# A change to a kernel

A Trainium2 kernel in raw Bass. Each change is traced through the code before it is run; then its result is given, and at the end why.

## The inputs

From the reference program:

~~~python
kernel_name = 'mk_decoder_postln_d1_seqx_r4_93de76'
~~~

The reference program's inputs, by name, type and shape:

~~~text
x: float32 [8, 256, 512]
ctx_2048: float32 [8, 256, 512]
L0_attn_Wq: float32 [512, 512]
L0_attn_Wk: float32 [512, 512]
L0_attn_Wv: float32 [512, 512]
L0_attn_Wo: float32 [512, 512]
L0_attn_Wdown: float32 [32, 32]
L0_attn_Wup: float32 [32, 32]
L0_xattn_decay: float32 [1, 16, 1]
L0_ffn_gate_cp: float32 [8134]
L0_ffn_up_cp: float32 [8134]
L0_ffn_down_cp: float32 [8134]
~~~

## The kernel

This version passes the check below. Parts that the changes do not touch are left out, as marked.

~~~python
import numpy as np
import concourse.bass as bass
from concourse import mybir
from contextlib import ExitStack
F32 = mybir.dt.float32
F32R = mybir.dt.float32r
U8 = mybir.dt.uint8
I32 = mybir.dt.int32
ALU = mybir.AluOpType
ACT = mybir.ActivationFunctionType
AX = mybir.AxisListType
P = 128
B, T, D = 8, 256, 512
H, DH = 16, 32
NTOK = B * T
TT = T // P
KT = D // P
MT = H * DH // P
# ... lines 19 to 27 left out
NG = 8
GROUP = INTER // NG
# ... lines 30 to 42 left out
def spline_tables():
# ... lines 44 to 71 left out
    by_hidden = (perm.reshape(RT, P)[tile_.reshape(-1)].T, np.tile(c_.reshape(1, -1), (P, 1)),
# ... lines 73 to 136 left out
    top = ExitStack()
    def sem(name):
        return top.enter_context(nc.semaphore(name))
    def sb(name, shape, dt=F32, stack=top):
        return stack.enter_context(nc.sbuf_tensor(name, shape, dt))
    x_v = x_d.rearrange("b (t p) d -> p b t d", p=P)
    out_v = out_d.rearrange("b (t p) d -> p (b t) d", p=P)
    x2_d = nc.dram_tensor("x2", [P, NTOK // P, D], F32).ap()
    with top:
        program(nc, sem, sb, top, x_v, xT_d, ctxT_d, (wq_d, wkT_d, wvT_d, woT_d, diag_d), decay_d,
                (windows_d, coef_hidden_d, coef_out_d), (moments_d, makers_d, masks_d), x2_d, out_v)
def program(nc, sem, sb, top, x_v, xT_d, ctxT_d, weights_d, decay_d, spline_d, ffn_d, x2_d, out_v):
    wq_d, wkT_d, wvT_d, woT_d, diag_d = weights_d
    windows_d, coef_hidden_d, coef_out_d = spline_d
    moments_d, makers_d, masks_d = ffn_d
# ... lines 152 to 158 stand in the diff
    ident = sb("ident", [P, P])
    splD = [sb(f"spline_coef_T_{n}", [P, NG, GROUP], F32R) for n in ("gate", "up")]
    downD = sb("spline_coef_T_down", [P, JT, 2, D], F32R)
    half = sb("constants", [P, 3, BT])
    const = half[:, :, 0:TT]
    r1a = sb("residual_odd", [P, TT, D])
    rs1 = sb("recurrence_plus_one", [P, TT, D])
    st6, mv = sb("bn_stats", [P, 2, TT, 6]), sb("mean_var", [P, 2, TT, 2])
    ve, rstd, behind = sb("var_eps", [P, 2, TT]), sb("rstd", [P, 2, TT]), sb("behind", [P, 2])
    size, size1, scl, mu, q1, q2, keep, rkeep, e1, e2, e3 = (
        sb(n, [P, TT]) for n in "size size_one scale scaled_size q1 q2 keep rstd_kept eps1 eps2 eps3".split())
    mk_dn = [sb(f"makers_out{i}", [P, JT * P], F32R) for i in range(2)]
    ms_gu = [sb(f"masks_hidden{i}", [P, GROUP // 4], I32) for i in range(2)]
    ms_dn = [sb(f"masks_out{i}", [P, JT * D // 4], I32) for i in range(2)]
    wt = [sb(f"weights_now{i}", [P, GROUP]) for i in range(2)]
# ... lines 174 to 180 left out
    early, late = ExitStack(), ExitStack()
    mk_gu = [sb(f"makers_hidden{i}", [P, 2 * P], F32R, early) for i in range(2)]
    rows = sb("spline_coef_rows", [P, ENT * 16], F32, early)
    windows = sb("spline_windows", [P, 3, 4, ENT], F32, early)
    coefs = [sb(f"spline_coef_{n}", [P, 4, ENT, 4], F32, early) for n in ("hidden", "out")]
    sums = sb("spline_sum", [P, ENT, 4], F32, early)
    term = sb("spline_term", [P, 2, ENT, 4], F32, early)
    early.close()
# ... lines 189 to 193 left out
    wgt = {n: (sb(f"w{n}_hi", [P, KT, D], F32R, attn), sb(f"w{n}_lo", [P, KT, D], F32R, attn)) for n in "qkvo"}
    xT = sb("xT_hi_lo", [P, 2, 2, KT, T], F32R, attn)
    xin = sb("xin_T", [P, KT, T], F32, attn)
    probs = sb("probs", [P, HG, TT, T], F32, attn)
    probsT = sb("probsT", [P, HG, TT, T], F32, attn)
    yT = sb("yT_hi", [P, MT, T], F32R, attn), sb("yT_lo", [P, MT, T], F32R, attn)
    V = sb("V", [P, TT, D], F32, attn)
    rsT = sb("recurrence_T", [P, KT, T], F32, attn)
    cin = sb("ctx_squared_T", [P, KT, T], F32, attn)
    xres = sb("xres", [P, TT, D], F32, attn)
    qk = [sb(f"{n}_heads", [P, MT, T], F32, attn) for n in "qk"]
    y = sb("heads_out", [P, T], F32, attn)
# ... lines 206 to 208 left out
    Rb = sb("inverse_by_query", [P, T], F32, attn)
# ... lines 210 to 220 left out
    def x2_of(b):
        return rs1 if b == B - 1 else x2b
# ... lines 223 to 225 left out
    wo_in = coefs[1][:].rearrange("p q n e -> p (q n e)").rearrange("p (m d) -> p m d", m=MT)
    wq_in = rows[:].rearrange("p (m d) -> p m d", m=MT)
    names = ("xin xres ctx dec "
             "q k v s t r y rs o "
             "xh qh kh vc exp pta ra yh csq rs1 "
             "xl max ptv yv yl ylp rinv rwide scan r1 bn1 mv1 x1 t2 bn2 mv2 x2 "
             "size size1 scl ts keep rkeep "
             "ve1 rstd1 e1 e2 e3 ve2 rstd2 x2st "
             "diag diagc foldq foldo kwh kwl qwh qwl vwh vwl owh owl "
             "tabs tabo mul sum dhi dlo spl spc "
             "fres xt fxh fxl f fh fl w wa ws wh wl wld "
# ... lines 237 to 251 left out
    def wait(eng, name, value):
        attend(eng, s[name], value)
    def three(out, w, x, first, last):
        (wh, wl), (xh, xl) = w, x
        nc.tensor.matmul(out, wh, xh, start=first, stop=False)
        nc.tensor.matmul(out, wh, xl, start=False, stop=False)
        return nc.tensor.matmul(out, wl, xh, start=False, stop=last)
    def x_of(nb, k):
        return [xT[:, nb % 2, h, k, :] for h in range(2)]
    WARM = 14
    def pe_warm(pe):
        pe.wait_ge(s_ident, 1)
        for i in range(WARM):
            nc.tensor.matmul(bank[4][:, 0:P], ident[:], ident[:], start=True, stop=True)
    def pe_diagonals(pe):
        pe.wait_ge(s_diag, 16)
        nc.tensor.matmul(MI[:, 0:P], diag[:, 0, :], diag[:, 0, :], start=True, stop=True)
        inc(nc.tensor.matmul(MI[:, P:2 * P], diag[:, 1, :], diag[:, 0, :], start=True, stop=True), "diag")
    def pe_first_k(pe):
        for k in range(KT):
# ... lines 272 to 278 stand in the diff
            if k == 1:
                pe_diagonals(pe)
    def pe_fold_q(pe, k):
        if k == 0:
            pe.wait_ge(s["diagc"], 2)
        if k % 2 == 0:
            pe.wait_ge(s_wq[k // 2], 16)
        for m in range(MT):
            last = nc.tensor.matmul(bank[4 + k][:, m * P:(m + 1) * P], wq_in[:, m, k * P:(k + 1) * P], fold_by[:, 0, :],
                                    start=True, stop=True)
        inc(last, "foldq")
    def pe_first_q(pe):
# ... lines 291 to 300 stand in the diff
        return three(VB[t][:], [x[:, t * P:(t + 1) * P] for x in x_of(nb, k)], [w[:, k, :] for w in wgt["v"]],
                     k == 0, k == KT - 1)
    def pe_first_v(pe, k):
        pe.wait_ge(s["vwh"], k + 1)
        pe.wait_ge(s["vwl"], k + 1)
        for t in range(TT):
            if k == 0:
                pe.wait_ge(s["qwl"], t + 1)
            last = pe_v_part(0, t, k)
            if k == KT - 1:
                inc(last, "v")
    def pe_fold_o(pe, m):
        if m == 0:
            pe.wait_ge(s_wo, 16)
            pe.wait_ge(s["qwl"], 3)
        elif m == 3:
            pe.wait_ge(s["owl"], 1)
        else:
            pe.wait_ge(s["vc"], 2)
        inc(nc.tensor.matmul(FOLD_O[m][:], fold_by[:, 1, :], wo_in[:, m, :], start=True, stop=True), "foldo")
    def spline_tiles(n, i):
        if n < 2:
            return range(4 * i, 4 * i + 4)
        return range(i, 16, 4)
# ... lines 325 to 341 stand in the diff
            if i == 0:
                pe.wait_ge(s["dlo"], n + 1)
            for at, t in enumerate(spline_tiles(n, i)):
                last = nc.tensor.transpose(out[:, at * P:(at + 1) * P], rows[:, t * P:(t + 1) * P], ident[:])
            inc(last, "spl")
# ... lines 347 to 353 stand in the diff
        elif b >= 4:
            wait(pe, "ws", 4 * (b - 4) + i + 1)
    def pe_project(pe, n, out, nb, m, part=range(KT)):
        for k in part:
# ... lines 358 to 403 stand in the diff
        wait(pe, "ptv", 12 * b + 3 * m)
        for t in range(TT):
            for g in range(HG):
                at = slice(g * DH, (g + 1) * DH)
                last = nc.tensor.matmul(S[g][:, t * T:(t + 1) * T], qk[0][at, m, t * P:(t + 1) * P],
                                        qk[1][at, m, :], start=True, stop=True)
                if t == TT - 1:
                    inc(last, "s")
    def pe_t(pe, b, m):
        if b == m == 0:
            pe.wait_ge(s_ident, 1)
        for g in range(HG):
            pe.wait_ge(s["exp"], 32 * b + 8 * m + 2 * g + 2)
            for kt in range(TT):
                for t in range(TT):
                    last = nc.tensor.transpose(S[g][:, kt * T + t * P:kt * T + (t + 1) * P],
                                               probs[:, g, t, kt * P:(kt + 1) * P], ident[:])
            inc(last, "t")
    def pe_r(pe, b, m):
        pe.wait_ge(s["rwide"], 4 * b + m + 1)
        wait(pe, "yv", 4 * b + m)
        for t in range(TT):
            last = nc.tensor.transpose(MI[:, T + t * P:T + (t + 1) * P], rwide[:, t, :], ident[:])
        inc(last, "r")
    def pe_pv(pe, b, m):
        pe.wait_ge(s["ra"], 4 * b + m + 1)
        if m == 0:
            pe.wait_ge(s["vc"], 2 * b + 2)
        for kt in range(TT):
            for g in range(HG):
                if kt == 0 and g == 0:
                    pe.wait_ge(s["pta"], 4 * b + m + 1)
                elif kt == 0:
                    pe.wait_ge(s["ptv"], 12 * b + 3 * m + g)
                h = HG * m + g
                last = nc.tensor.matmul(MI[g * DH:(g + 1) * DH, 0:T], V[:, kt, h * DH:(h + 1) * DH],
                                        probsT[:, g, kt, :], start=kt == 0, stop=kt == TT - 1)
        inc(last, "y")
    def pe_rs(pe, b, t):
        pe.wait_ge(s["scan"], 4 * b + 4)
        if b == B - 1:
            out = S[2 + t]
            wait(pe, "ptv", 12 * B)
        else:
            out = RB[t]
            if t == 0:
                pe.wait_ge(s["kh"], 4 * b + 8)
                extra_done(pe, b, 3)
            else:
                pe.wait_ge(s["r1"], 2 * b + 1)
        for k in range(KT):
            last = nc.tensor.transpose(out[:, k * P:(k + 1) * P], rsT[:, k, t * P:(t + 1) * P], ident[:])
        inc(last, "rs")
    def o_bank(b, t):
        return S[t] if b == B - 1 else OB[t]
    def pe_o(pe, b, t):
        if b == B - 1:
            wait(pe, "pta", 4 * B)
            wait(pe, "ptv", 12 * B)
        else:
            pe.wait_ge(s["vc"], 2 * b + 3 + t)
        if b == 0 and t == 0:
            pe.wait_ge(s["owh"], MT)
            pe.wait_ge(s["owl"], MT)
        if t == 0:
            pe.wait_ge(s["yh"], 4 * b + 3)
            pe.wait_ge(s["ylp"], 3 * b + 3)
        for m in range(MT):
            if m == MT - 1 and t == 0:
                pe.wait_ge(s["yh"], 4 * b + 4)
                pe.wait_ge(s["yl"], b + 1)
            last = three(o_bank(b, t)[:], [v[:, m, t * P:(t + 1) * P] for v in yT], [w[:, m, :] for w in wgt["o"]],
                         m == 0, m == MT - 1)
        inc(last, "o")
    def pe_batch(pe, b):
        nb, proj, post = b + 1, b < B - 1, b > 0
        early, rest = range(0, 2), range(2, KT)
        if b == 0:
            pe_fold_o(pe, 0)
        else:
            pe_s(pe, b, 0)
            pe_o(pe, b - 1, 0)
            pe_o(pe, b - 1, 1)
        pe_t(pe, b, 0)
        if b == 0:
            pe_fold_o(pe, 1)
            pe_fold_o(pe, 2)
        if post:
            pe_rs(pe, b - 1, 0)
        pe_r(pe, b, 0)
        if post:
            pe_rs(pe, b - 1, 1)
        pe_extra(pe, b, 0)
        if b == 0:
# ... lines 498 to 556 stand in the diff
    def act_weight_hi(act, n, k):
        if n == "k":
            act.wait_ge(s_wk[k], 16)
            inc(nc.scalar.copy(wgt["k"][0][:, k, :], wk_in[:, k, :]), "kwh")
        elif n == "q":
            act.wait_ge(s["foldq"], k + 1)
            inc(nc.scalar.copy(wgt["q"][0][:, k, :], bank[4 + k][:]), "qwh")
        elif n == "v":
            act.wait_ge(s_wv[k // 2], 16)
            inc(nc.scalar.copy(wgt["v"][0][:, k, :], wv_in[:, k, :]), "vwh")
        else:
            act.wait_ge(s["foldo"], k + 1)
            inc(nc.scalar.copy(wgt["o"][0][:, k, :], FOLD_O[k][:]), "owh")
    def act_spline_hi(act, n):
        act.wait_ge(s["sum"], 4 * n + 4)
# ... lines 572 to 575 left out
    def act_qkh(act, nb, m, i, src=None):
        n = "qk"[i]
        act.wait_ge(s[n], 4 * nb + m + 1)
        wait(act, "s", 16 * nb - 12 + 4 * m)
        inc(nc.scalar.copy(qk[i][:, m, :], (src or (QB, KB)[i][m])[:, 0:T]), n + "h")
# ... lines 581 to 584 left out
    def act_exp(act, b, m):
        for g in range(HG):
            act.wait_ge(s["max"], 16 * b + 4 * m + g + 1)
            for t in range(TT):
                inc(nc.scalar.activation(probs[:, g, t, :], S[g][:, t * T:(t + 1) * T], ACT.Exp,
# ... lines 590 to 595 left out
    def act_heads(act, b, m):
# ... lines 597 to 600 left out
        inc(nc.scalar.copy(Rb[:], MI[:, T:2 * T]), "ra")
    def act_rs1(act, b):
        for t in range(TT):
            act.wait_ge(s["rs"], 2 * b + t + 1)
            wait(act, "t2", 2 * b)
            inc(nc.scalar.activation(rs1[:, t, :], (S[2 + t] if b == B - 1 else RB[t])[:], ACT.Copy, bias=1.0), "rs1")
# ... lines 607 to 611 left out
            act_job_hi(act, 4 * (b - 4) + i)
    def act_batch(act, b):
        nb, proj, post = b + 1, b < B - 1, b > 0
        act_exp(act, b, 0)
        act_extra_hi(act, b - 1, 3)
        if b == 0:
            act_v(act, 0, 0)
            act_v(act, 0, 1)
        act_heads(act, b, 0)
        if b == 0:
            for m in range(MT):
                act_weight_hi(act, "o", m)
        if post:
            act_rs1(act, b - 1)
        act_extra(act, b, 0)
# ... lines 627 to 656 stand in the diff
        act_extra_hi(act, b, 2)
        if not proj:
            nc.scalar.activation(silu_ready[:], nmax[:, 0, 0:1], ACT.Silu)
        act_heads(act, b, 3)
        if proj:
            act_extra(act, b, 3)
            act_v(act, nb, 0)
# ... lines 664 to 672 stand in the diff
            act_spline_hi(act, b)
    def dve_first_xl(dve, kp):
        dve.wait_ge(s["xh"], kp + 1)
        inc(nc.vector.tensor_tensor(xT[:, 0, 1, 2 * kp:2 * kp + 2, :], xin[:, 2 * kp:2 * kp + 2, :],
                                    xT[:, 0, 0, 2 * kp:2 * kp + 2, :].bitcast(F32), ALU.subtract), "xl")
    def dve_weight_lo(dve, n, k):
        hi, lo = (v[:, k, :] for v in wgt[n])
        dve.wait_ge(s[n + "wh"], k + 1)
        src = wk_in[:, k, :] if n == "k" else bank[4 + k][:] if n == "q" else FOLD_O[k][:]
        inc(nc.vector.tensor_tensor(lo, src, hi.bitcast(F32), ALU.subtract), n + "wl")
    def dve_extra(dve, b, i):
        if 1 <= b <= 3:
            n = b - 1
            dve.wait_ge(s["spl"], 4 * n + i + 1)
            o = splD[n][:, 2 * i:2 * i + 2, :].rearrange("p g k -> p (g k)") if n < 2 else downD[:, i // 2, i % 2, :]
            inc(nc.vector.tensor_copy(o, extra_bank(b, i)[:]), "spc")
        elif b >= 4:
            dve_job(dve, 4 * (b - 4) + i, extra_bank(b, i))
    def dve_y(dve, b, m):
# ... lines 692 to 697 left out
        inc(nc.vector.tensor_tensor(y[:], MI[:, 0:T], Rb[:], ALU.mult), "yv")
    def dve_yl(dve, b):
        dve.wait_ge(s["yh"], 4 * b + 4)
        inc(nc.vector.tensor_tensor(yT[1][:, MT - 1, :], y[:], yT[0][:, MT - 1, :].bitcast(F32), ALU.subtract), "yl")
    def dve_stats(dve, b, i):
        ready, r1 = ("r1", "ts")[i], r1_of(b)
        for t in range(TT):
            dve.wait_ge(s[ready], 2 * b + t + 1)
            inc(nc.vector.bn_stats(st6[:, i, t, :], r1[:, t, :]), f"bn{i + 1}")
# ... lines 707 to 719 left out
    def dve_r1(dve, b, t):
# ... lines 721 to 723 left out
        inc(nc.vector.tensor_tensor(r1_of(b)[:, t, :], o_bank(b, t)[:], xres[:, t, :], ALU.add), "r1")
# ... lines 725 to 740 left out
    def dve_batch(dve, b):
        proj, post = b < B - 1, b > 0
        dve_max(dve, b, 0)
        dve_extra(dve, b - 1, 3)
        if b >= 2:
            dve_stats(dve, b - 2, 1)
        if post:
            dve_r1(dve, b - 1, 0)
            dve_r1(dve, b - 1, 1)
        dve_inverse(dve, b, 0)
        dve_heads(dve, b, 0)
        if b == 0:
            for m in range(MT):
                dve_weight_lo(dve, "o", m)
        dve_y(dve, b, 0)
        dve_max(dve, b, 1)
        dve_extra(dve, b, 0)
        if post:
# ... lines 759 to 767 stand in the diff
        if not proj:
            dve_scan(dve, b, range(2))
        dve_inverse(dve, b, 2)
        dve_heads(dve, b, 2)
# ... lines 772 to 779 stand in the diff
        if post:
            dve_size(dve, b - 1)
        if not proj:
            dve_scan(dve, b, range(2, KT))
# ... lines 784 to 797 stand in the diff
            wait(dve, "rs", 2 * b)
        for k in part:
            inc(nc.vector.tensor_tensor_scan(rsT[:, k, :], dec[:, k:k + 1].to_broadcast([P, T]),
                                             cin[:, k, :], 0.0, ALU.mult, ALU.add), "scan")
    def pool_value_lo(pool, k):
        hi, lo = (v[:, k, :] for v in wgt["v"])
        pool.wait_ge(s["vwh"], k + 1)
        inc(nc.gpsimd.tensor_tensor(lo, wv_in[:, k, :], hi.bitcast(F32), ALU.subtract), "vwl")
# ... lines 806 to 812 stand in the diff
                                    xT[:, nb % 2, 0, at, :].bitcast(F32), ALU.subtract), "xl")
    def pool_csq(pool, b, kp):
        pool.wait_ge(s["ctx"], 16 * b + 16)
        part = cin[:, 2 * kp:2 * kp + 2, :]
        inc(nc.gpsimd.tensor_tensor(part, part, part, ALU.mult), "csq")
    def pool_yl(pool, b, m):
        pool.wait_ge(s["yh"], 4 * b + m + 1)
        inc(nc.gpsimd.tensor_tensor(yT[1][:, m, :], y[:], yT[0][:, m, :].bitcast(F32), ALU.subtract), "ylp")
    def pool_spline(pool, n, k):
        if n == k == 0:
            pool.wait_ge(s["tabs"], 32)
        if n == 2 and k == 0:
            pool.wait_ge(s["tabo"], 16)
        w = windows[:, n, k, :].rearrange("p (n o) -> p n o", o=1).to_broadcast([P, ENT, 4])
# ... lines 827 to 829 left out
        elif k >= 2:
# ... lines 831 to 850 left out
    def pool_times(pool, b):
        pool.wait_ge(s["rs1"], 2 * b + 2)
        for t in range(TT):
            pool.wait_ge(s["x1"], 2 * b + t + 1)
            v = r1_of(b)[:, t, :]
            inc(nc.gpsimd.tensor_tensor(v, v, rs1[:, t, :], ALU.mult), "t2")
# ... lines 857 to 885 left out
        wait(pool, "x2st", 16 * b)
        for t in range(TT):
            inc(nc.gpsimd.tensor_scalar(x2_of(b)[:, t, :], r1_of(b)[:, t, :], mv[:, 1, t, 0:1], rkeep[:, t:t + 1],
                                        ALU.subtract, ALU.mult), "x2")
    def pool_extra(pool, b, i):
        if b >= 4:
            pool_job_lo(pool, 4 * (b - 4) + i)
    def pool_batch(pool, b):
        post, spline = b > 0, b < 3
        if 1 <= b <= 3:
            pool_spline_lo(pool, b - 1)
        if b == 0:
            pool_x(pool, 1, 0)
            pool_x(pool, 1, 1)
# ... lines 900 to 908 stand in the diff
        pool_extra(pool, b, 0)
        if post:
            pool_norm1(pool, b - 1)
        if spline:
# ... lines 913 to 918 stand in the diff
            pool_spline(pool, b, 1)
            pool_spline(pool, b, 2)
        pool_yl(pool, b, 2)
        pool_extra(pool, b, 2)
        if spline:
            pool_spline(pool, b, 3)
        if post:
            pool_scaled(pool, b - 1)
    def sp_batch(sp, b):
        if b + 3 < B:
            sp.wait_ge(s["xl"], 2 * b + 6)
            inc(sp.dma_start(xin[:], xT_d[b + 3]), "xin", 16)
        elif b == B - 2:
            wait(sp, "xl", 2 * B)
            for t in range(2):
                sp_x2in(sp, 0, t)
        if b == B - 1:
            wait(sp, "r1", 2 * b)
# ... lines 937 to 943 left out
        wait(sp, "r1", 2 * b)
# ... lines 945 to 960 left out
    def pe_job(pe, i, out):
# ... lines 962 to 970 left out
        for piece, (w_, x_) in enumerate(by):
            last = nc.tensor.matmul(out[:, piece * GROUP:(piece + 1) * GROUP], w_, x_, start=True, stop=True)
        inc(last, "w")
# ... lines 974 to 980 left out
    def dve_job(dve, i, src):
# ... lines 982 to 990 left out
        inc(nc.vector.copy_predicated(wt[i % 2][:], m, src[:, GROUP:2 * GROUP]), "ws")
    def act_job_hi(act, i):
        act.wait_ge(s["ws"], i + 1)
        if i == 2 * NG + 6 * 2 * JT:
            wait(act, "r1", 2 * B)
# ... lines 996 to 1003 left out
            pool_makers(pool, i // 2 + 2, True)
    def dve_job_lo(dve, i):
        hi, lo = job_parts(i)
        dve.wait_ge(s["wh"], i + 1)
        inc(nc.vector.tensor_tensor(lo, wt[i % 2][:], hi.bitcast(F32), ALU.subtract), "wld")
    def pool_makers_out(pool, g):
        wait(pool, "ws", 2 * NG + 2 * JT * (g - 1))
        pool_makers(pool, g, False)
    def pool_makers(pool, g, hidden):
        if hidden:
            pool.dma_start(mk_gu[g % 2][:], makers_d[g][:, 0:2 * P]).then_inc(s_mkg[g % 2], 16)
            pool.dma_start(ms_gu[g % 2][:], masks_d[g][:, 0:GROUP // 4]).then_inc(s_msg[g % 2], 16)
        else:
            pool.dma_start(mk_dn[g % 2][:], makers_d[g][:, 2 * P:]).then_inc(s_mkd[g % 2], 16)
# ... lines 1018 to 1027 stand in the diff
            wait(pe, "fxl", BT * n + t)
        for k in range(KT):
            last = nc.tensor.transpose(out[:, k * P:(k + 1) * P], x2in[:, t % 2, k * P:(k + 1) * P], ident[:])
        inc(last, "xt")
# ... lines 1032 to 1038 stand in the diff
    def dve_x2l(dve, n, t, src):
        dve.wait_ge(s["fxh"], BT * n + t + 1)
        inc(nc.vector.tensor_tensor(x2T[:, 1, :, t * P:(t + 1) * P], src[:].rearrange("p (k t) -> p k t", k=KT),
                                    x2T[:, 0, :, t * P:(t + 1) * P].bitcast(F32), ALU.subtract), "fxl")
    def pe_features(pe, n, i, out):
# ... lines 1044 to 1053 stand in the diff
        for h in range(2):
            last = nc.tensor.matmul(out[:], moments[:, q, c, :], x2T[:, h, c, :], start=h == 0, stop=h == 1)
        inc(last, "f")
    def act_fh(act, n, i, src):
        q, c = divmod(i, CELLS)
        act.wait_ge(s["f"], NFT * n + i + 1)
        if q and c == 0:
            for gq in range(QUAD):
                act.wait_ge(s_feat[gq], 16 * CELLS * (n + 1))
        elif n and c == 0:
            for gq in range(QUAD):
                act.wait_ge(s_feat[QUAD + gq], 16 * CELLS * n)
        elif i == 0:
            act.wait_ge(s["spl"], 12)
            act.wait_ge(s["dlo"], 3)
        inc(nc.scalar.copy(by_cell[:, c, 0, :], src[:]), "fh")
    def dve_fl(dve, n, i, src):
        c = i % CELLS
        dve.wait_ge(s["fh"], NFT * n + i + 1)
        inc(nc.vector.tensor_tensor(by_cell[:, c, 1, :], src[:], by_cell[:, c, 0, :].bitcast(F32), ALU.subtract), "fl")
    def sp_features(sp, n, g, c):
        q, gq = divmod(g, QUAD)
        sp.wait_ge(s["fl"], NFT * n + CELLS * q + c + 1)
# ... lines 1077 to 1083 stand in the diff
        if t >= 2 or n:
            wait(sp, "xt", BT * n + t - 1)
        if t == 0:
            sp.wait_ge(s["x2st"], 32 * n + 32)
        sp.dma_start(x2in[:, t % 2, :], x2_d[:, BT * n + t, :]).then_inc(s_x2in[t % 2], 16)
    def pe_gate_up(pe, n, g, j):
        i = NG * n + g
        if j == 0:
            if n == g == 0:
                wait(pe, "wl", 2 * NG)
                wait(pe, "fl", CELLS)
            pe.wait_ge(s_feat[g], 16 * CELLS * (n + 1))
        for w, (bk, name) in enumerate(((G, "g"), (U, "u"))):
            wait(pe, "silu" if w == 0 else "hm", JT * i + j)
            o = slice(j * P, (j + 1) * P)
            inc(three(bk[:], (splD[w][:, g, o], w_lo[w][:, g, o]), [feat[:, g, h, :] for h in range(2)], True, True), name)
# ... lines 1100 to 1103 left out
    def pe_down(pe, step, t):
# ... lines 1105 to 1112 left out
        if g == 0 and n == 0:
            wait(pe, "r1", 2 * B)
            wait(pe, "rs1", 2 * B)
        elif g == 0:
            wait(pe, "add", BT * (n - 1) + t + 1)
        for j in range(JT):
            last = three(Dn[t][:], [hid[:, g % 2, h, j, t * P:(t + 1) * P] for h in range(2)], [dn[g][:, h, j, :] for h in range(2)],
                         g == 0 and j == 0, g == NG - 1 and j == JT - 1)
        if g == NG - 1:
            inc(last, "d")
        elif t == BT - 1:
            inc(last, "hused")
# ... lines 1125 to 1127 left out
    def pe_turn(pe, n, g, at):
        if n == 0 and (g, at) in OWN:
            pe_features(pe, 0, OWN[g, at], F)
        elif (g, at) in AHEAD and n < NB - 1:
            i = AHEAD[g, at]
            if i < BT:
                pe_xt(pe, n + 1, i, F)
            else:
                pe_features(pe, n + 1, i - BT, F)
    def act_turn(act, n, g, at):
        if n == 0 and (g, at) in OWN:
            act_fh(act, 0, OWN[g, at], F)
        elif (g, at) in AHEAD and n < NB - 1:
            i = AHEAD[g, at]
            if i < BT:
                act_x2h(act, n + 1, i, F)
            else:
                act_fh(act, n + 1, i - BT, F)
    def dve_turn(dve, n, g, at):
        if n == 0 and (g, at) in OWN:
            dve_fl(dve, 0, OWN[g, at], F)
        elif (g, at) in AHEAD and n < NB - 1:
            i = AHEAD[g, at]
            if i < BT:
                dve_x2l(dve, n + 1, i, F)
            else:
                dve_fl(dve, n + 1, i - BT, F)
# ... lines 1155 to 1157 left out
    def pe_fill(pe, n, g, k):
        i = job_of(n, g, k)
        if i is not None:
            wait(pe, "ws", i)
# ... lines 1162 to 1199 left out
    def act_hh(act, n, g, j):
        i = NG * n + g
        act.wait_ge(s["hm"], JT * i + j + 1)
        if j == 0:
            if g >= 2:
                wait(act, "hused", (NG - 1) * n + g - 1)
            elif g == 1:
# ... lines 1207 to 1260 left out
    def dve_step(dve, n, g):
# ... lines 1262 to 1290 left out
        if n == 0:
            if g == 0:
                dve_stats(dve, B - 1, 0)
            elif g == 2:
                dve_size(dve, B - 1)
            elif g == 3:
                dve_stats(dve, B - 1, 1)
        elif g == 1:
            for t in range(BT):
                dve_out_stats(dve, n - 1, t)
        elif g == 2:
            dve_out_aggr(dve, n - 1)
        elif g == 3:
# ... lines 1304 to 1317 left out
        else:
            wait(pool, "out", 16 * BT * n)
        inc(pool.dma_start(res[:], x2_d[:, BT * n:BT * n + BT, :]), "fres", 16)
    with nc.Block() as block:
        @block.tensor
        def _(pe):
            pe_warm(pe)
            pe_first_k(pe)
            for k in range(KT):
                pe_fold_q(pe, k)
            pe_first_q(pe)
            pe_first_v(pe, 0)
            pe_first_v(pe, 1)
            pe_s(pe, 0, 0)
            pe_first_v(pe, 2)
# ... lines 1333 to 1341 stand in the diff
            pe.wait_ge(s["ws"], 2 * NG + 1)
            pe_job(pe, 2 * NG + 1, X)
            pe_o(pe, B - 1, 1)
            pe.wait_ge(s["ws"], 2 * NG + 2)
            pe_job(pe, 2 * NG + 2, X)
            for n in range(NB):
                for g in range(NG):
                    pe_step(pe, n, g)
            for t in range(BT):
                pe_down(pe, (NB - 1, NG - 1), t)
        @block.scalar
        def _(act):
            for kp in range(2):
                act.dma_start(xin[:, 2 * kp:2 * kp + 2, :], xT_d[0][:, 2 * kp:2 * kp + 2, :]).then_inc(s_xin0[kp], 16)
            act_first_xh(act, 0)
            act_weight_hi(act, "k", 0)
            act_weight_hi(act, "k", 1)
            act_first_xh(act, 1)
            act_weight_hi(act, "k", 2)
            act_weight_hi(act, "k", 3)
# ... lines 1362 to 1379 stand in the diff
                act_job_hi(act, i)
            for n in range(NB):
                for g in range(NG):
                    act_step(act, n, g)
        @block.vector
        def _(dve):
            dve_first_xl(dve, 0)
            dve_weight_lo(dve, "k", 0)
            dve_weight_lo(dve, "k", 1)
            dve_first_xl(dve, 1)
            dve_weight_lo(dve, "k", 2)
            dve_weight_lo(dve, "k", 3)
            for k in range(KT):
                dve_weight_lo(dve, "q", k)
# ... lines 1394 to 1400 stand in the diff
            dve_r1(dve, B - 1, 1)
            dve_job(dve, 2 * NG + 2, X)
            for n in range(NB):
                for g in range(NG):
                    dve_step(dve, n, g)
            for t in range(BT):
                dve_add(dve, NB - 1, t)
                dve_out_stats(dve, NB - 1, t)
                dve.wait_ge(s["bn"], BT * (NB - 1) + t + 1)
                inc(nc.vector.bn_aggr(fmv[:, t, :], fst6[:, t, :]), "mv")
                if t:
                    dve_out(dve, NB - 1, t - 1)
            dve_out(dve, NB - 1, BT - 1)
        @block.gpsimd
# ... lines 1415 to 1459 left out
        def _(sp):
# ... lines 1461 to 1470 left out
            sp.wait_ge(s["xl"], 2)
# ... lines 1472 to 1476 left out
            sp.wait_ge(s["xl"], 4)
            inc(sp.dma_start(xin[:], xT_d[2]), "xin", 16)
            sp.wait_ge(s["foldo"], MT)
# ... lines 1480 to 1508 left out
def kernel(**inputs):
# ... lines 1510 to 1514 left out
    def by_feature(v):
        return v.transpose(0, 2, 1).reshape(B, KT, P, T).transpose(0, 2, 1, 3)
# ... lines 1517 to 1523 left out
    arrays = {"x": x, "xT": by_feature(x), "ctxT": by_feature(ctx), "Wq": by_row(wq), "WkT": by_row(wk.T),
              "WvT": by_row(wv.T), "WoT": by_row(wo.T),
              "diagonals": np.stack([diagonal(wdown.T), diagonal(wup)], 1),
              "decay": np.repeat(decay.reshape(KT, HG), DH, 1).T,
# ... lines 1528 to 1531 left out
    args.append(nc.dram_tensor("out_x", (B, T, D), F32, kind="ExternalOutput").ap())
# ... lines 1533 to 1535 left out
~~~

## The check

Each version is built for the chip and then run in the instruction-level simulator with its race detector on. The run must end, and the outputs must be finite and agree with the reference within bounds. A version can fail by a data race, a semaphore race, a deadlock, NaN or inf, wrong values, a read of memory that it has not written, or a refusal by the build. The simulator fills memory that was never written with NaN and refuses most reads of bytes that still belong to an earlier tile.

## Change 1, to the kernel above

~~~diff
--- before.py
+++ after.py
@@ -152,7 +152,7 @@
     bank = [top.enter_context(nc.psum_tensor(f"bank{i}", [P, 512], F32)) for i in range(8)]
     S, MI = bank[0:4], bank[7]
     A_, B_, C_ = bank[4:7]
-    QB, KB = (C_, B_, B_, A_), (A_, C_, C_, B_)
+    QB, KB = (B_, A_, C_, B_), (C_, B_, A_, C_)
     VB, OB, RB = (A_, B_), (A_, B_), (C_, A_)
     FOLD_O, XB = (C_, B_, A_, C_), (B_, A_, C_, C_)
     Dn, G, U, F, X = bank[0:4], bank[4], bank[5], bank[6], bank[7]
@@ -272,7 +272,7 @@
             pe.wait_ge(s["kwh"], k + 1)
             pe.wait_ge(s["kwl"], k + 1)
             pe.wait_ge(s["xl"], k // 2 + 1)
-            for m in range(MT):
+            for m in range(2):
                 last = three(bank[m][:, 0:T], [w[:, k, m * P:(m + 1) * P] for w in wgt["k"]], x_of(0, k), k == 0, k == KT - 1)
                 if k == KT - 1:
                     inc(last, "k")
@@ -291,10 +291,8 @@
         for k in range(KT):
             pe.wait_ge(s["qwh"], k + 1)
             pe.wait_ge(s["qwl"], k + 1)
-            for m in range(MT):
-                if k == 0:
-                    pe.wait_ge(s["kh"], m + 1)
-                last = three(bank[m][:, 0:T], [w[:, k, m * P:(m + 1) * P] for w in wgt["q"]], x_of(0, k), k == 0, k == KT - 1)
+            for m in range(2):
+                last = three(bank[2 + m][:, 0:T], [w[:, k, m * P:(m + 1) * P] for w in wgt["q"]], x_of(0, k), k == 0, k == KT - 1)
                 if k == KT - 1:
                     inc(last, "q")
     def pe_v_part(nb, t, k):
@@ -325,17 +323,14 @@
     def pe_extra(pe, b, i):
         if b == 0:
             return
-        nb = b + 1
         if i == 0:
             wait(pe, "r1", 2 * b)
-        elif b == B - 1:
-            wait(pe, "fl" if i == 3 else "fxl", 1 if i == 3 else 2 * i - 1)
         elif i == 1:
-            pe.wait_ge(s["kh"], 4 * nb + 1)
-        else:
-            pe.wait_ge(s["kh"], 4 * nb + 3)
-            if i == 3:
-                extra_done(pe, b, 2)
+            pe.wait_ge(s["kh"], 4 * b + 3)
+        elif i == 2 and b < B - 1:
+            pe.wait_ge(s["kh"], 4 * b + 5)
+        else:
+            extra_done(pe, b, i - 1)
         out = extra_bank(b, i)
         if b <= 3:
             n = b - 1
@@ -347,7 +342,7 @@
         else:
             pe_job(pe, 4 * (b - 4) + i, out)
     def extra_bank(b, i):
-        return (B_, C_, B_, C_)[i] if b == B - 1 else XB[i]
+        return A_ if b == B - 1 and i else XB[i]
     def extra_done(pe, b, i):
         if 1 <= b <= 3:
             wait(pe, "spc", 4 * (b - 1) + i + 1)
@@ -358,46 +353,47 @@
             last = three(out[:, 0:T], [w[:, k, m * P:(m + 1) * P] for w in wgt[n]], x_of(nb, k), k == 0, k == KT - 1)
             if k == KT - 1:
                 inc(last, n)
-    def pe_q(pe, nb, m):
+    def pe_q(pe, b, m):
         if m == 0:
-            pe.wait_ge(s["xh"], 2 * nb + 2)
-            pe.wait_ge(s["xl"], 2 * nb + 2)
+            pe.wait_ge(s["xh"], 2 * b + 2)
+            pe.wait_ge(s["xl"], 2 * b + 2)
+            wait(pe, "qh", 4 * b)
+        elif m == 1:
+            wait(pe, "kh", 4 * b - 1)
+            extra_done(pe, b - 1, 1)
+        elif m == 2:
             pe.wait_ge(s["owl"], 4)
-            wait(pe, "rs1", 2 * nb - 3)
-        elif m == 1:
+            wait(pe, "rs1", 2 * b - 1)
+        else:
             pe.wait_ge(s["owl"], 2)
-            wait(pe, "r1", 2 * nb - 2)
-            extra_done(pe, nb - 1, 0)
+            wait(pe, "r1", 2 * b)
+            extra_done(pe, b, 0)
+        pe_project(pe, "q", QB[m], b, m)
+    def pe_k(pe, b, m, part=range(KT)):
+        if m == 0:
+            wait(pe, "kh", 4 * b)
         elif m == 2:
-            pe.wait_ge(s["qh"], 4 * nb + 2)
-        else:
-            pe.wait_ge(s["kh"], 4 * nb + 1)
-            extra_done(pe, nb - 1, 1)
-        pe_project(pe, "q", QB[m], nb, m)
-    def pe_k(pe, nb, m, part=range(KT)):
-        if m == 0:
-            pe.wait_ge(s["owl"], 4)
-            wait(pe, "rs1", 2 * nb - 2)
-        elif m == 2:
-            pe.wait_ge(s["kh"], 4 * nb + 2)
+            pe.wait_ge(s["owl"], 3)
+            wait(pe, "rs1", 2 * b)
         elif 0 in part:
-            wait(pe, "qh", 4 * nb + m)
-        pe_project(pe, "k", KB[m], nb, m, part)
+            wait(pe, "qh", 4 * b + m)
+        pe_project(pe, "k", KB[m], b, m, part)
     def pe_v0(pe, nb):
-        pe.wait_ge(s["qh"], 4 * nb + 4)
+        pe.wait_ge(s["qh"], 4 * nb + 2)
         for k in range(KT):
             last = pe_v_part(nb, 0, k)
         inc(last, "v")
     def pe_v1(pe, nb, part):
         if 0 in part:
-            pe.wait_ge(s["kh"], 4 * nb + 4)
+            pe.wait_ge(s["kh"], 4 * nb + 2)
         for k in part:
             last = pe_v_part(nb, 1, k)
             if k == KT - 1:
                 inc(last, "v")
     def pe_s(pe, b, m):
         if b == m == 0:
-            pe.wait_ge(s["qh"], 4)
+            pe.wait_ge(s["kh"], 2)
+            pe.wait_ge(s["qh"], 2)
         pe.wait_ge(s["qh"], 4 * b + m + 1)
         pe.wait_ge(s["kh"], 4 * b + m + 1)
         wait(pe, "pta", 4 * b + m)
@@ -498,59 +494,46 @@
             pe_fold_o(pe, 3)
         pe_pv(pe, b, 0)
         pe_s(pe, b, 1)
+        pe_q(pe, b, 2)
+        pe_k(pe, b, 2)
+        pe_q(pe, b, 3)
+        pe_t(pe, b, 1)
+        pe_k(pe, b, 3, early)
+        pe_r(pe, b, 1)
+        pe_k(pe, b, 3, rest)
+        pe_extra(pe, b, 1)
+        pe_pv(pe, b, 1)
+        pe_s(pe, b, 2)
         if proj:
             pe_q(pe, nb, 0)
             pe_k(pe, nb, 0)
             pe_q(pe, nb, 1)
         else:
-            pe_xt(pe, 0, 0, C_)
-            pe_xt(pe, 0, 1, A_)
-        pe_t(pe, b, 1)
+            pe_xt(pe, 0, 0, B_)
+            pe_xt(pe, 0, 1, C_)
+        pe_t(pe, b, 2)
         if proj:
             pe_k(pe, nb, 1, early)
-        pe_r(pe, b, 1)
+        pe_r(pe, b, 2)
         if proj:
             pe_k(pe, nb, 1, rest)
-            pe_extra(pe, b, 1)
-        pe_pv(pe, b, 1)
-        if not proj:
-            pe_extra(pe, b, 1)
-        pe_s(pe, b, 2)
-        if proj:
-            pe_q(pe, nb, 2)
-            pe_k(pe, nb, 2)
-            pe_q(pe, nb, 3)
-        else:
-            pe_xt(pe, 0, 2, B_)
-            pe_xt(pe, 0, 3, A_)
-        pe_t(pe, b, 2)
-        if proj:
-            pe_k(pe, nb, 3, early)
-        pe_r(pe, b, 2)
-        if proj:
-            pe_k(pe, nb, 3, rest)
-            pe_extra(pe, b, 2)
+        pe_extra(pe, b, 2)
         pe_pv(pe, b, 2)
-        if not proj:
-            pe_extra(pe, b, 2)
         pe_s(pe, b, 3)
         if proj:
             pe_v0(pe, nb)
             pe_v1(pe, nb, range(0, 2))
         else:
-            pe_features(pe, 0, 0, C_)
-            pe_features(pe, 0, 1, A_)
-            pe_features(pe, 0, 2, B_)
+            pe_xt(pe, 0, 2, B_)
+            pe_xt(pe, 0, 3, C_)
         pe_t(pe, b, 3)
         if proj:
             pe_v1(pe, nb, range(2, 3))
         pe_r(pe, b, 3)
         if proj:
             pe_v1(pe, nb, range(3, 4))
-            pe_extra(pe, b, 3)
+        pe_extra(pe, b, 3)
         pe_pv(pe, b, 3)
-        if not proj:
-            pe_extra(pe, b, 3)
     def act_first_xh(act, kp):
         act.wait_ge(s_xin0[kp], 16)
         inc(nc.scalar.copy(xT[:, 0, 0, 2 * kp:2 * kp + 2, :], xin[:, 2 * kp:2 * kp + 2, :]), "xh")
@@ -627,30 +610,25 @@
         act_yh(act, b, 0)
         act_exp(act, b, 1)
         act_extra_hi(act, b, 0)
-        if proj:
-            act_qkh(act, nb, 0, 0)
+        act_qkh(act, b, 2, 0)
         act_heads(act, b, 1)
-        if proj:
-            act_qkh(act, nb, 0, 1)
-            act_qkh(act, nb, 1, 0)
-            act_qkh(act, nb, 1, 1)
-        else:
-            act_x2h(act, 0, 0, C_)
-            act_x2h(act, 0, 1, A_)
+        act_qkh(act, b, 2, 1)
+        act_qkh(act, b, 3, 0)
+        act_qkh(act, b, 3, 1)
         act_extra(act, b, 1)
         act_yh(act, b, 1)
         act_exp(act, b, 2)
         act_extra_hi(act, b, 1)
         if proj:
-            act_qkh(act, nb, 2, 0)
+            act_qkh(act, nb, 0, 0)
         act_heads(act, b, 2)
         if proj:
-            act_qkh(act, nb, 2, 1)
-            act_qkh(act, nb, 3, 0)
-            act_qkh(act, nb, 3, 1)
-        else:
-            act_x2h(act, 0, 2, B_)
-            act_x2h(act, 0, 3, A_)
+            act_qkh(act, nb, 0, 1)
+            act_qkh(act, nb, 1, 0)
+            act_qkh(act, nb, 1, 1)
+        else:
+            act_x2h(act, 0, 0, B_)
+            act_x2h(act, 0, 1, C_)
         act_extra(act, b, 2)
         act_yh(act, b, 2)
         act_exp(act, b, 3)
@@ -664,9 +642,8 @@
             act_yh(act, b, 3)
             act_v(act, nb, 1)
         else:
-            act_fh(act, 0, 0, C_)
-            act_fh(act, 0, 1, A_)
-            act_fh(act, 0, 2, B_)
+            act_x2h(act, 0, 2, B_)
+            act_x2h(act, 0, 3, C_)
             act_yh(act, b, 3)
             act_extra(act, b, 3)
         if b < 3:
@@ -759,9 +736,6 @@
             dve_stats(dve, b - 1, 0)
         dve_inverse(dve, b, 1)
         dve_heads(dve, b, 1)
-        if not proj:
-            dve_x2l(dve, 0, 0, C_)
-            dve_x2l(dve, 0, 1, A_)
         dve_y(dve, b, 1)
         dve_max(dve, b, 2)
         dve_extra(dve, b, 1)
@@ -772,8 +746,8 @@
         if proj:
             dve_scan(dve, b, range(KT))
         else:
-            dve_x2l(dve, 0, 2, B_)
-            dve_x2l(dve, 0, 3, A_)
+            dve_x2l(dve, 0, 0, B_)
+            dve_x2l(dve, 0, 1, C_)
         dve_y(dve, b, 2)
         dve_max(dve, b, 3)
         dve_extra(dve, b, 2)
@@ -784,14 +758,12 @@
         dve_inverse(dve, b, 3)
         dve_heads(dve, b, 3)
         if not proj:
-            dve_fl(dve, 0, 0, C_)
+            dve_x2l(dve, 0, 2, B_)
+            dve_x2l(dve, 0, 3, C_)
         dve_y(dve, b, 3)
         dve_yl(dve, b)
         if not proj:
-            dve_fl(dve, 0, 1, A_)
-            dve_fl(dve, 0, 2, B_)
             dve_extra(dve, b, 3)
-            dve_fl(dve, 0, 3, A_)
     def dve_scan(dve, b, part):
         if 0 in part:
             dve.wait_ge(s["csq"], 2 * b + 2)
@@ -806,7 +778,7 @@
     def pool_x(pool, nb, kp):
         at = slice(2 * kp, 2 * kp + 2)
         wait(pool, "xin", 16 * nb)
-        wait(pool, "v", 2 * nb - 2)
+        wait(pool, "k", 4 * nb - 4)
         inc(nc.gpsimd.tensor_copy(xT[:, nb % 2, 0, at, :], xin[:, at, :]), "xh")
         pool.wait_ge(s["xh"], 2 * nb + kp + 1)
         inc(nc.gpsimd.tensor_tensor(xT[:, nb % 2, 1, at, :], xin[:, at, :],
@@ -900,9 +872,6 @@
         if b >= 2:
             pool_norm2(pool, b - 2)
         pool_extra(pool, b - 1, 3)
-        if b + 2 < B:
-            pool_x(pool, b + 2, 0)
-            pool_x(pool, b + 2, 1)
         pool_yl(pool, b, 0)
         pool_csq(pool, b, 0)
         pool_csq(pool, b, 1)
@@ -913,6 +882,9 @@
             pool_spline(pool, b, 0)
         pool_yl(pool, b, 1)
         pool_extra(pool, b, 1)
+        if b + 2 < B:
+            pool_x(pool, b + 2, 0)
+            pool_x(pool, b + 2, 1)
         if post:
             pool_times(pool, b - 1)
         if spline:
@@ -1018,10 +990,10 @@
             pool.dma_start(ms_dn[g % 2][:], masks_d[g][:, GROUP // 4:]).then_inc(s_msd[g % 2], 16)
     def pe_xt(pe, n, t, out):
         pe.wait_ge(s_x2in[t % 2], 16 * (2 * n + t // 2 + 1))
-        if n == 0 and t == 2:
-            wait(pe, "ws", 4 * (B - 1 - 4) + 1)
+        if n == 0 and t == 0:
+            wait(pe, "qh", 4 * B)
         elif n == 0:
-            wait(pe, "rs1" if t < 2 else "fxl", 2 * B - 2 if t < 2 else 2)
+            wait(pe, "kh" if t == 1 else "fxl", 4 * B if t == 1 else t - 1)
         elif t == 0:
             wait(pe, "fl", NFT * n)
         else:
@@ -1032,7 +1004,7 @@
     def act_x2h(act, n, t, src):
         act.wait_ge(s["xt"], BT * n + t + 1)
         if n == 0:
-            wait(act, "v", 2 * B)
+            wait(act, "k", 4 * B)
         else:
             wait(act, "f", NFT * n)
         inc(nc.scalar.copy(x2T[:, 0, :, t * P:(t + 1) * P], src[:].rearrange("p (k t) -> p k t", k=KT)), "fxh")
@@ -1044,10 +1016,8 @@
         if i == 0:
             pe.wait_ge(s["fxl"], BT * n + BT)
             pe.wait_ge(s["moments"], 16)
-        if n == 0 and i in (0, 2):
-            wait(pe, "ws", 4 * (B - 1 - 4) + 2 + i // 2)
-        elif n == 0 and i == 3:
-            pe.wait_ge(s["fl"], 2)
+        if n == 0 and i in (2, 3):
+            wait(pe, "ws" if i == 2 else "fl", 2 * NG if i == 2 else 1)
         elif i > 1 or n:
             wait(pe, "fl", NFT * n + i)
         q, c = divmod(i, CELLS)
@@ -1077,7 +1047,7 @@
         if n:
             wait(sp, "u", JT * (NG * (n - 1) + g + 1))
         elif g == c == 0:
-            wait(sp, "v", 2 * B)
+            wait(sp, "k", 4 * B)
         sp.dma_start(feat[c * SLOTS:(c + 1) * SLOTS, g, :, :].bitcast(F32),
                      by_cell[gq * SLOTS:(gq + 1) * SLOTS, c, :, :].bitcast(F32)).then_inc(s_feat[g], 16)
     def sp_x2in(sp, n, t):
@@ -1333,9 +1303,12 @@
             pe_first_v(pe, 3)
             for b in range(B):
                 pe_batch(pe, b)
+            pe_features(pe, 0, 0, B_)
+            pe_features(pe, 0, 1, C_)
             pe_rs(pe, B - 1, 0)
             pe_rs(pe, B - 1, 1)
-            pe_features(pe, 0, 3, A_)
+            pe_features(pe, 0, 2, A_)
+            pe_features(pe, 0, 3, B_)
             pe.wait_ge(s["yv"], 4 * B)
             pe_job(pe, 2 * NG, X)
             pe_o(pe, B - 1, 0)
@@ -1362,18 +1335,21 @@
             act.wait_ge(s["diag"], 1)
             inc(nc.scalar.mul(fold_by[:, 0, :], MI[:, 0:P], float(DH) ** -0.5), "diagc")
             inc(nc.scalar.copy(fold_by[:, 1, :], MI[:, P:2 * P]), "diagc")
-            for m in range(MT):
+            for m in range(2):
                 act_qkh(act, 0, m, 1, bank[m])
             for k in range(KT):
                 act_weight_hi(act, "q", k)
             for k in range(KT):
                 act_weight_hi(act, "v", k)
-            for m in range(MT):
-                act_qkh(act, 0, m, 0, bank[m])
+            for m in range(2):
+                act_qkh(act, 0, m, 0, bank[2 + m])
             for b in range(B):
                 act_batch(act, b)
+            act_fh(act, 0, 0, B_)
+            act_fh(act, 0, 1, C_)
             act_rs1(act, B - 1)
-            act_fh(act, 0, 3, A_)
+            act_fh(act, 0, 2, A_)
+            act_fh(act, 0, 3, B_)
             act_job_hi(act, 2 * NG - 1)
             for i in range(2 * NG, AHEAD_JOBS):
                 act_job(act, i, X)
@@ -1394,7 +1370,11 @@
             dve.wait_ge(s["dec"], 16)
             for b in range(B):
                 dve_batch(dve, b)
+            dve_fl(dve, 0, 0, B_)
+            dve_fl(dve, 0, 1, C_)
             dve_stats(dve, B - 2, 1)
+            dve_fl(dve, 0, 2, A_)
+            dve_fl(dve, 0, 3, B_)
             dve_job(dve, 2 * NG, X)
             dve_r1(dve, B - 1, 0)
             dve_job(dve, 2 * NG + 1, X)
~~~

### Trace

1. Hunks in order.
- Bank table: QB becomes (B_, A_, C_, B_), KB becomes (C_, B_, A_, C_). VB, OB, RB, FOLD_O and XB stay.
- pe_first_k, pe_first_q: only m=0,1, k into bank0 and bank1, q into bank2 and bank3, and the `kh` wait inside is removed.
- pe_extra, extra_bank: new waits on kh, and A_ for i of 1 to 3 in the last batch.
- pe_q, pe_k, pe_v0, pe_v1: new waits on qh, kh, rs1, r1, owl, and the argument becomes b.
- pe_s: first call waits kh 2 and qh 2.
- pe_batch: m=2,3 of the current b follow pe_s(b,1), and m=0,1 of nb follow pe_s(b,2). The xt transposes shift, and the features leave for the tail.
- act_batch, dve_batch: matching order.
- pool_x: waits k instead of v and is moved later in pool_batch.
- pe_xt, act_x2h, pe_features, sp_features: new waits.
- Main blocks: features 0 to 3 in the tail, prologue copies for m<2.

2. Prologue. Does the q projection overwrite k values not yet copied? k lies in bank0 and bank1, q in bank2 and bank3, so the dropped `kh` wait guarded a reuse that is gone. pe_s(0,0) writes all of S = bank[0:4]. `pe.wait_ge(s["kh"], 2)` and `pe.wait_ge(s["qh"], 2)` cover all four copies, because ACT increments kh twice (`for m in range(2): act_qkh(act, 0, m, 1, bank[m])`) and qh twice.

3. Batch 0 on PE. fold_o(0) goes to C_, 1 to B_, 2 to A_, 3 to C_. q(0,2) goes to C_ after owl 4, k(0,2) to A_ after owl 3, q(0,3) to B_ after owl 2. k(0,3) to C_ waits `qh` 4*0+3 = 3, the copy of q(0,2). These reuses are ordered. pe_s(0,2) waits qh 3 and kh 3, whose projections stand before it on PE. q(1,0) to B_ waits qh 4, k(1,0) to C_ waits kh 4, q(1,1) to A_ waits kh 3, k(1,1) to B_ waits qh 5. v0 to A_ waits qh 6 and v1 to B_ waits kh 6. Each names the copy of the bank's last holder.

4. Counts at the end of batch 0. ACT issues act_qkh for k in the order (0,0), (0,1), then k2 and k3 of b=0, then k0 and k1 of nb=1. That is kh = 2+2+2 = 6, and qh = 6 likewise. Under the old code all four of nb=1 were done here, which gave kh = 8. Does any unchanged line still rely on 8?

5. xT slot. pool_x(2) overwrites slot 0, last read by k(0,3) after q(0,3). `wait(pool, "k", 4 * nb - 4)` is k >= 4, met by k(0,3), and the v reads of batch 0 came earlier on PE. The slot is safe. pool_x(2) stands after pool_csq(0) and pool_yl(0,1), whose producers do not need xT of batch 2. The `ctx` loads on SP are in lines left out, so nothing more can be said about them.

6. qk buffers. act_qkh for (1,0) waits s >= 16-12 = 4, the four increments of pe_s(0,0). For (1,2) it waits 12, that is pe_s(0,2). Both are already behind on PE, so neither blocks.

7. Batch 1 on PE, b=1, post true. The order is pe_s(1,0), pe_o(0,0), pe_o(0,1), pe_t(1,0), pe_rs(0,0), pe_r(1,0), pe_rs(0,1), pe_extra(1,0), pe_pv(1,0), pe_s(1,1), then pe_q(1,2), pe_k(1,2), pe_q(1,3), pe_k(1,3). pe_s(1,0) needs qh 5 and kh 5, and 6 are there. pe_o(0,0) needs vc 3, which is not tied to kh.

8. pe_rs(0,0): b is 0, not B-1, so the else branch applies, with t == 0: `pe.wait_ge(s["kh"], 4 * b + 8)`. That is kh >= 8, and no hunk changes pe_rs. Who supplies increments 7 and 8? They are act_qkh(act, 1, 2, 1) and act_qkh(act, 1, 3, 1) in act_batch(1). act_qkh first waits `s[n]` at 4*1+2+1 = 7 for k. k reaches 7 only by pe_project from pe_k(1,2), which stands after pe_rs(0,0) on the same PE queue.

9. Can PE get past the wait? pe_k is issued by the same engine program after the blocked wait_ge, and the Trainium skill's PSUM page says matmuls start in program order. Only act_qkh raises kh among the printed lines, and its name is made by `n + "h"`. The count sticks at 6 while 8 is asked. Does pe_rs have a path where the wait is skipped? For t == 0, only for b == B-1 = 7, reached in the tail. The wait fails to be met on every schedule.

10. Consequence on the others. ACT reaches act_rs1(0) and waits rs 1. It sits before act_qkh(1,2,0), so ACT stops too. DVE and Pool run out of input soon after. Nothing breaks the circle PE pe_rs → kh 8 → ACT → k 7 → PE.

11. Remaining places, briefly. pe_extra(1,1) to A_ waits kh 7, after k(1,2) on PE. pe_extra(1,2) to C_ waits kh 9, k(2,0). pe_extra(1,3) waits extra_done(1,2). In batch 7 pe_xt(0,0) to B_ waits qh 32 and pe_xt(0,1) to C_ waits kh 32, both supplied by batch 7's m=3. extra i=1 in A_ follows kh 31. The tail features B_, C_ wait fxl 4. These orders hold, but are never reached.

12. Weighing. The bank reuse in batch 0 is ordered and no race shows there. The stale kh target in pe_rs(0,0) asks for two increments that PE itself must enable later, so a hang in batch 1 is certain and comes before any output. The forecast is a deadlock.

Verdict before the run: it deadlocks (chance of passing: 2 in 100).

### Result

The version deadlocked.

~~~text
DeadlockException: Deadlock detected!
simulate(): machine quiescent with 22 timeline(s) still parked — deadlock:
  core 0 I-5130: parked on SemWait { wait: SyncWait { sync_type: semaphore, id: 109, ant_name: Some("s_r"), wait_mode: sem_ge_imm, wait_value: Some(5), wait_reg: None }, receive_overhead_ns: 4 }
  core 0 I-595: parked on SemWait { wait: SyncWait { sync_type: semaphore, id: 115, ant_name: Some("s_kh"), wait_mode: sem_ge_imm, wait_value: Some(8), wait_reg: None }, receive_overhead_ns: 29 }
  core 0 I-6783: parked on SemWait { wait: SyncWait { sync_type: semaphore, id: 110, ant_name: Some("s_y"), wait_mode: sem_ge_imm, wait_value: Some(5), wait_reg: None }, receive_overhead_ns: 11 }
  core 0 I-8617: parked on SemWait { wait: SyncWait { sync_type: semaphore, id: 120, ant_name: Some("s_yh"), wait_mode: sem_ge_imm, wait_value: Some(5), wait_reg: None }, receive_overhead_ns: 35 }
[cut]
~~~

## Trying a fix

Steps 8 and 9 found it: I-595, parked on `s_kh` for 8, is `pe_rs(0, 0)`'s unchanged `4 * b + 8`; the new order gives 6. The repair can wait for `C_`'s last projection, `KB[0]` of batch b+1: its copy is `4 * b + 5`. The message is cut.

~~~diff
--- before.py
+++ after.py
@@ -444,5 +444,5 @@
             out = RB[t]
             if t == 0:
-                pe.wait_ge(s["kh"], 4 * b + 8)
+                pe.wait_ge(s["kh"], 4 * b + 5)
                 extra_done(pe, b, 3)
             else:
~~~

Copies 5 and 6 of `kh` come in the preceding batch, so the wait for `4 * b + 5` can pass, and it still covers `k(b+1, 0)` in `C_`; `extra_done(pe, b, 3)` covers the later extra job there. The printed bank reuse of later batches also agrees. The main risk is a second fault hidden by the hang: `pool_x` now follows `pool_csq`, while the `ctx` loads and buffer aliases rest on left-out lines. Passing is more likely than not. Chance of passing: 80 in 100.

The patched version passed the check.

The run bears out the cause and ends the deadlock. The hidden fault that the forecast feared from the left-out `ctx` loads did not show. The patch cures the fault and gives up nothing of the change: `pe_s(pe, b, 0)`, earlier in PE's batch, already waits for the same `kh` count, so no order is added. The patched version was not run on a chip.

## Why change 1 failed

The deciding rule is in the code: a wait cannot be met by an increment that needs work queued behind the wait on the same engine. Before the change, all four k projections of the next batch were issued in the batch before, so `4 * b + 8` was reachable. A chip would hang too (not run); the Trainium skill's page on debugging hangs lists unsatisfiable semaphore waits as a cause.

The trace in hindsight. The forecast of a deadlock was right. Steps 4 and 8 decided it, and both hold.

Step 10 is false in "ACT reaches act_rs1(0) and waits rs 1". `act_heads(act, b, 0)` stands before `act_rs1(act, b - 1)` and copies `MI[:, T:2 * T]`, which `pe_r(1,0)` writes after `pe_rs(0,0)`. So ACT likely stops there, on the wait for `s_r` to reach 5; the wait line of `act_heads` is left out and the message names no engine. The circle still holds.

Step 5 left the `ctx` loads on SP open because their lines are left out; that the patched version passes suggests no fault there in the simulator. Step 1 is loose where it says that the argument becomes b: `pe_q` and `pe_k` change it, while `pe_v0` and `pe_v1` keep `nb`.

To carry over. When projections are moved to a later point of a pipelined loop, recount every unchanged wait on their copy semaphores, at its place in the engine's own queue. The target must cover the copy that frees the bank, and no increment that it counts may depend, directly or through another engine, on work queued behind the wait.
